# A change to a kernel

A Trainium2 kernel in Tile for eight cores. Each change is traced through the code before it is run; then its result is given, and at the end why.

## The inputs

From the reference program:

~~~python
kernel_name = 'mk_adj_preln_d1_adj_r2_c908dc'
_drawn_inputs = setup_float32
def setup_float32(seed: int=0):
    np.random.seed(seed)
    _w = jnp.asarray
    def _rec_inputs():
        import jax
        import jax.numpy as jnp
        _gk = jax.random.key(0)
        x = -8.776e-05 + 1 * jax.random.normal(jax.random.fold_in(_gk, 1), (10000, 128), jnp.float32)
        _a = jax.random.bernoulli(jax.random.fold_in(_gk, 2), 0.0002, (10000, 10000))
        _a = jnp.logical_or(_a, jnp.eye(10000, dtype=bool))
        _af = _a.astype(jnp.float32)
        _af = _af * jax.random.uniform(jax.random.fold_in(_gk, 3), (10000, 10000), jnp.float32, 0.05, 1)
        adj = _af
        return (x, adj)
    x, adj = _rec_inputs()
    def _L0_gnn_setup():
        import jax, jax.numpy as jnp
        import numpy as np
        N_USER = 10000
        N_ITEM = 10000
        HID = 128
        key = jax.random.key(0)
        k1, k2, k3, k4, k5, k6, k7 = jax.random.split(key, 7)
        scale = 1.0 / np.sqrt(HID)
        return {'user_feat': jax.random.normal(k1, (N_USER, HID), dtype=jnp.float32), 'item_feat': jax.random.normal(k2, (N_ITEM, HID), dtype=jnp.float32), 'adj': jax.random.uniform(k3, (N_USER, N_ITEM), dtype=jnp.float32), 'W_item': jax.random.uniform(k4, (HID, HID), dtype=jnp.float32, minval=-scale, maxval=scale), 'b_item': jax.random.uniform(k5, (HID,), dtype=jnp.float32, minval=-scale, maxval=scale), 'W_user': jax.random.uniform(k6, (HID, HID), dtype=jnp.float32, minval=-scale, maxval=scale), 'b_user': jax.random.uniform(k7, (HID,), dtype=jnp.float32, minval=-scale, maxval=scale)}
    _L0_gnn_all = _L0_gnn_setup()
    _L0_gnn_in = {k: v for k, v in _L0_gnn_all.items() if k in ('item_feat', 'W_item', 'b_item', 'W_user', 'b_user')}
    del _L0_gnn_all
    return {'x': x, 'adj': adj, 'L0_gnn_item_feat': _L0_gnn_in['item_feat'], 'L0_gnn_W_item': _L0_gnn_in['W_item'], 'L0_gnn_b_item': _L0_gnn_in['b_item'], 'L0_gnn_W_user': _L0_gnn_in['W_user'], 'L0_gnn_b_user': _L0_gnn_in['b_user']}
def setup_float32(seed=0):
    import zlib
    import numpy as np
    out = dict(_drawn_inputs(seed))
    spreads = {}
    factors = {}
    for name, (base, spread) in spreads.items():
        noise = np.random.default_rng([zlib.crc32(name.encode()), seed]).standard_normal(out[name].shape)
        drawn = base * np.exp(spread * noise) if base else spread * noise
        out[name] = jnp.asarray(drawn.astype(out[name].dtype))
    for name, factor in factors.items():
        out[name] = (out[name] * factor).astype(out[name].dtype)
    return out
def setup_inputs():
    return {k: jnp.asarray(v).astype(jnp.bfloat16) for k, v in setup_float32(0).items()}
~~~

## The kernel

This version passes the check below.

~~~python
from concourse import bass, mybir, masks
from concourse.libnrt import CoreAddress, get_dma_mask_from_physical
from concourse.replica_groups import logical_to_physical_core_id
BF = mybir.dt.bfloat16
F32 = mybir.dt.float32
U32 = mybir.dt.uint32
AF = mybir.ActivationFunctionType
OP = mybir.AluOpType
E = mybir.EngineType
GROUP = [list(range(8))]
P = 128
R0 = 1152
R = 1264
NT = 10
SEQ = [0, 1, 2, 3, 4, 5, 8, 9, 6, 7]
NNAT = 6
LAST_SPLIT = [(20, 30), (30, 36), (36, 40)]
def input_shard_spec():
    return {"L0_gnn_item_feat": (("core_b", "hbm"), None)}
def peer(arm, rank):
    phys = logical_to_physical_core_id(arm.logical - arm.logical % 8 + rank, arm.node_id_4)
    to = CoreAddress.from_physical(phys)
    same = phys == arm.pa.phys
    return to, (0xFFFF if same else get_dma_mask_from_physical(arm.pa.phys, phys))
def kernel(tc, ins, outs):
    nc = tc.nc
    adj, x, out = ins["adj"], ins["x"], outs[0]
    feat = ins["L0_gnn_item_feat"]
    pid = nc.sync.partition_id()
    with (
        tc.sbuf_pool(name="const", bufs=1) as cp,
        tc.sbuf_pool(name="tr", bufs=6) as trp,
        tc.psum_pool(name="ps", bufs=2) as psp,
        tc.psum_pool(name="pso", bufs=4) as pso,
        tc.manual_schedule(engines={E.SP, E.DVE, E.Activation, E.PE}),
    ):
        fl = cp.tile([P, 10, 2 * P], BF, name="fl")
        wi = cp.tile([P, P], BF, name="wi")
        wu = cp.tile([P, P], BF, name="wu")
        bias = cp.tile([P, P], BF, name="bias")
        bi = cp.tile([P, P], BF, name="bi")
        ident = cp.tile([P, P], BF, name="ident")
        ones = cp.tile([P, P], BF, name="ones")
        eps = cp.tile([P, 1], F32, name="eps")
        xs = cp.tile([P, NT, P], BF, name="xs")
        natl = [cp.tile([P, 4, 64 * (b - a)], BF, name=f"natl{a}") for a, b in LAST_SPLIT]
        nat = [cp.tile([P, 4, 1280], BF, name=f"nat{i}") for i in range(NNAT)]
        nc.scalar.dma_start(out=fl[:, 0:5, :], in_=feat[0:1280, :].rearrange("(q p e) f -> p q (e f)", p=P, e=2))
        nc.scalar.dma_start(out=wi[:], in_=ins["L0_gnn_W_item"][:, :])
        nc.scalar.dma_start(out=fl[:, 5:9, :], in_=feat[1280:2304, :].rearrange("(q p e) f -> p q (e f)", p=P, e=2))
        masks.make_identity(nc, ident[:])
        nc.vector.memset(ones[:], 0.0)
        nc.vector.memset(ones[0:1, :], 1.0)
        nc.vector.memset(eps[:], 1e-5)
        warm = cp.tile([P, 1], F32, name="warm")
        nc.vector.memset(fl[96:128, 9, :], 0.0)
        nc.vector.memset(bias[:], 0.0)
        nc.vector.memset(xs[:, 8:10, :], 0.0)
        nc.scalar.dma_start(out=fl[0:98, 9, :], in_=feat[2304:2500, :].rearrange("(p e) f -> p (e f)", e=2))
        nc.scalar.dma_start(out=bi[:], in_=ins["L0_gnn_b_item"][:].rearrange("(o f) -> o f", o=1).broadcast_to([P, P]))
        nc.scalar.activation(warm[:], eps[:], AF.Sqrt)
        nc.gpsimd.dma_start(out=bias[0:1, :], in_=ins["L0_gnn_b_user"][:].rearrange("(o f) -> o f", o=1))
        nc.gpsimd.dma_start(out=wu[:], in_=ins["L0_gnn_W_user"][:, :])
        first = nc.s_assert_within(nc.sync.snap(R * pid - (R - R0) * ((pid + 7) // 8)), 0, 10000 - R,
                                   skip_runtime_bounds_check_because="partition_id is in range(8)")
        def x_load():
            nc.sync.dma_start(out=xs[:, 0:8, :].rearrange("p (s e) f -> p s (e f)", e=2),
                              in_=x[bass.ds(first, 1024), :].rearrange("(s p e) f -> p s (e f)", p=P, e=2))
            nc.sync.dma_start(out=xs[0:120, 8:10, :].rearrange("p e f -> p (e f)"),
                              in_=x[bass.ds(first + 1024, 240), :].rearrange("(p e) f -> p (e f)", e=2))
        nrag = cp.tile([P, 2, 2560], BF, name="nrag")
        nc.gpsimd.memset(nrag[:].bitcast(U32), 0)
        nc.gpsimd.memset(natl[-1][:, :, 2500 - 64 * LAST_SPLIT[-1][0]:], 0.0)
        for i in range(1, NNAT, 2):
            nc.gpsimd.memset(nat[i][:, :, 1220:1280], 0.0)
        pwarm = psp.tile([P, 4, P], F32, name="ph")
        for k in range(28):
            nc.tensor.matmul(pwarm[:, 0, :], lhsT=ones[:], rhs=ones[:], start=True, stop=True)
        wT = cp.tile([P, 2, P], BF, name="wT")
        pw = psp.tile([P, 4, P], BF, name="ptr")
        nc.tensor.transpose(pw[:, 0, :], wi[:], ident[:])
        nc.scalar.copy(wT[:, 0, :], pw[:, 0, :])
        hl = cp.tile([P, 20, P], BF, name="hl")
        fT = cp.tile([P, 20, P], BF, name="fT")
        flv = fl[:].rearrange("p q (e f) -> p (q e) f", e=2)
        hcopies = []
        pts = {}
        def f_transposes(g):
            pts[g] = psp.tile([P, 4, P], BF, name="ptr")
            for k in range(4):
                nc.tensor.transpose(pts[g][:, k, :], flv[:, 4 * g + k, :], ident[:])
            nc.scalar.copy(fT[:, 4 * g:4 * g + 4, :], pts[g][:])
        f_transposes(0)
        for g in range(5):
            if g < 4:
                f_transposes(g + 1)
            ph = psp.tile([P, 4, P], F32, name="ph")
            for k in range(4):
                u = 4 * g + k
                nc.tensor.matmul(ph[:, k, :], lhsT=fT[:, u, :], rhs=wT[:, 0, :], start=True, stop=True)
            hcopies.append(nc.vector.tensor_tensor(hl[:, 4 * g:4 * g + 4, :], ph[:],
                                                   bi[:].rearrange("p (o f) -> p o f", o=1).broadcast_to([P, 4, P]),
                                                   OP.add))
        hs = [cp.tile([P, 4, 10 * P], BF, name=f"hs{i}") for i in range(2)]
        every = cp.tile([P, 7, 5, 2 * P], BF, name="every")
        osb = cp.tile([P, NT, P], BF, name="osb")
        uT = cp.tile([P, NT, P], BF, name="uT")
        un = cp.tile([P, NT, P], BF, name="un")
        st = cp.tile([P, NT, 6], F32, name="st")
        mv = cp.tile([P, NT, 2], F32, name="mv")
        rstd = cp.tile([P, NT], F32, name="rstd")
        nmr = cp.tile([P, NT], F32, name="nmr")
        def user_branch():
            for t in range(NT):
                nc.vector.bn_stats(st[:, t, :], xs[:, t, :])
            for t in range(NT):
                nc.vector.bn_aggr(mv[:, t, :], st[:, t, :])
            nc.scalar.activation(rstd[:], mv[:, :, 1], AF.Sqrt, bias=eps[:], scale=1.0)
            nc.vector.reciprocal(rstd[:], rstd[:])
            nc.vector.scalar_tensor_tensor(nmr[:], mv[:, :, 0], -1.0, rstd[:], OP.mult, OP.mult)
            for t in range(NT):
                nc.scalar.activation(un[:, t, :], xs[:, t, :], AF.Identity, bias=nmr[:, t:t + 1],
                                     scale=rstd[:, t:t + 1])
        def user_transposes():
            pw = psp.tile([P, 4, P], BF, name="ptr")
            nc.tensor.transpose(pw[:, 0, :], wu[:], ident[:])
            nc.scalar.copy(wT[:, 1, :], pw[:, 0, :])
            for t0 in range(0, NT, 4):
                n = min(4, NT - t0)
                pt = psp.tile([P, 4, P], BF, name="ptr")
                for k in range(n):
                    nc.tensor.transpose(pt[:, k, :], un[:, t0 + k, :], ident[:])
                nc.scalar.activation(uT[:, t0:t0 + n, :], pt[:, 0:n, :], AF.Relu)
        def hblk(q, e):
            o = (2 * (q % 20 // 4) + e) * P
            return hs[q // 20][:, q % 4, o:o + P]
        pos = {}
        def dep(later, earlier):
            tc.add_manual_dep(later.ins, earlier.ins.name,
                              mybir.DependencyInfo(mybir.DependencyClass.Sync, mybir.DependencyReason.DATA))
        gates = {(0, 1, 0): [4]}
        def load(t, hf):
            s, eo = t // 2, t % 2
            n = nat[(2 * SEQ.index(t) + hf) % NNAT]
            tr = trp.tile([P, 20, 4, 64], BF, name="tr")
            parts = [(20 * hf, 20 * hf + 20, n)]
            if t == SEQ[-1] and hf == 1:
                parts = [(qa, qb, natl[i]) for i, (qa, qb) in enumerate(LAST_SPLIT)]
            for qa, qb, n in parts:
                w = min(64 * qb, 2500) - 64 * qa
                rows = adj[bass.ds(first + 256 * s, 256 if s < 4 else 192), :]
                rows = rows.rearrange("(m e) (a j) -> e m a j", e=2, a=4)[eo][:, :, 64 * qa:64 * qa + w]
                for bl in range(4 if s < 4 else 3):
                    d = nc.sync.dma_start(out=n[:, bl, 0:w],
                                          in_=rows[32 * bl:32 * bl + 32].rearrange("r a j -> a r j"),
                                          **({"cond": pid > 0} if s == 4 and bl == 2 else {}))
                    for h in gates.get((t, hf, bl), []):
                        dep(d, hcopies[h])
                ql = qa - 20 * hf
                nq = qb - qa
                nbl = 4 if s < 4 else 3
                nc.vector.transpose(
                    tr[:, ql:ql + nq, 0:nbl].bitcast(U32).rearrange("p q b r -> p b q r"),
                    n[:, 0:nbl, 0:64 * nq].bitcast(U32).rearrange("p b (q r) -> p b q r", r=32))
                if s == 4:
                    nc.vector.transpose(
                        tr[:, ql:ql + nq, 3].bitcast(U32),
                        nrag[:, eo, 64 * qa:64 * qb].bitcast(U32).rearrange("p (q r) -> p q r", r=32))
            return tr
        def ragged_load():
            rows = adj[bass.ds(first + 1216, 48), :].rearrange("(m e) (a j) -> a m e j", e=2, a=4)
            for a in range(4):
                nc.sync.dma_start(out=nrag[32 * a:32 * a + 24, :, 0:2500], in_=rows[a], cond=pid > 0)
        def mms(t, hf, tr):
            if hf == 0:
                pos[t] = pso.tile([P, P], F32, name="po")
            po = pos[t][:]
            for ql in range(20):
                q = hf * 20 + ql
                trv = tr[:, ql, :, :].rearrange("p b (r e) -> p (b r) e", e=2)
                for e in range(2):
                    nc.tensor.matmul(po, lhsT=trv[:, :, e], rhs=hblk(q, e), start=(q == 0 and e == 0), stop=False)
            if hf == 1 and t > 0:
                umm(t)
        def umm(t):
            nc.tensor.matmul(pos[t][:], lhsT=uT[:, t, :], rhs=wT[:, 1, :], start=False, stop=False)
            nc.tensor.matmul(pos[t][:], lhsT=ones[:], rhs=bias[:], start=False, stop=True)
        with tc.collective(replica_groups=GROUP, shared_outs=[hs[0][:], hs[1][:], every[:]], sems=7) as cc:
            for arm in tc.SwitchCoreId([E.Pool], n=128):
                me = arm.logical % 8
                k = me % 4
                for hf in range(2):
                    xf = []
                    for i in range(4):
                        dsts = []
                        for r in range(me - k, me - k + 4):
                            to, m = peer(arm, r)
                            assert m == 0xFFFF
                            dsts.append(bass.Dst(hs[hf][32 * k:32 * k + 32, i, :], rid=to.rid, pnc=to.pnc,
                                                 write_sem=cc.sems[hf].sem))
                        src = hl[32 * i:32 * i + 32, 10 * hf:10 * hf + 10, :].rearrange("p u f -> p (u f)")
                        xf.append(bass.RemoteDMATransfer(dma_engine_mask=0xF << (4 * i), srcs=[src], dsts=dsts))
                    cc.remote_dma_fused(xf)
            for hf in range(2):
                cc.wait_inc(cc.sems[hf], 64, acquire=[hs[hf][:]])
            def epi(t):
                nc.vector.scalar_tensor_tensor(osb[:, t, :], pos.pop(t)[:], 0.0, xs[:, t, :], OP.max, OP.add)
                s = t // 2
                last = s == SEQ[-1] // 2
                if t % 2 == 0 and not last:
                    return
                t0 = t if last else t - 1
                sem = cc.sems[2 + s]
                n = P if s < 4 else 120
                r0 = 256 * s
                r1 = min(r0 + 256, R0)
                own = out[r0:r1, :].rearrange("(p e) f -> p (e f)", e=2)
                dst = out[R0:, :].rearrange("(k i) f -> i k f", k=7)[r0:r0 + 2 * n]
                dst = dst.rearrange("(p e) k f -> p k (e f)", e=2)
                mine = osb[0:(r1 - r0) // 2, 2 * s:2 * s + 2, :].rearrange("p e f -> p (e f)")
                theirs = every[0:n, :, s, :]
                for arm in tc.SwitchCoreId([E.Pool], n=128):
                    me = arm.logical % 8
                    total = sum(bin(peer(arm, r)[1]).count("1") for r in range(1, 8))
                    if me > 0:
                        to, m = peer(arm, 0)
                        cc.remote_dma(every[0:n, me - 1, s, P * (t0 % 2):P * (t % 2 + 1)],
                                      osb[0:n, t0:t + 1, :].rearrange("p e f -> p (e f)"),
                                      remote_sem=sem, pid=to.pnc, routing_id=to.rid, dma_engine_mask=m)
                    elif not last:
                        nc.gpsimd.dma_start(out=own, in_=mine)
                        cc.wait_inc(sem, total, acquire=[every[:, :, s, :]])
                        nc.gpsimd.dma_start(out=dst, in_=theirs)
                    elif t % 2 == 1:
                        cc.wait_inc(sem, total * 2, acquire=[every[:, :, s, :]])
                if last and t % 2 == 1:
                    for arm in tc.SwitchCoreId([E.SP], n=128):
                        if arm.logical % 8 == 0:
                            nc.sync.dma_start(out=own, in_=mine)
                            nc.sync.dma_start(out=dst, in_=theirs)
            due = {}
            for i, t in enumerate(SEQ[:-1]):
                due.setdefault(2 * i + 2 + max(0, 3 - i), []).append(t)
            trs = [load(0, 0)]
            x_load()
            trs.append(load(0, 1))
            user_branch()
            mms(0, 0, trs[0])
            mms(0, 1, trs[1])
            user_transposes()
            umm(0)
            for i in range(2, 2 * NT):
                if i == 9:
                    ragged_load()
                tr = load(SEQ[i // 2], i % 2)
                mms(SEQ[i // 2], i % 2, tr)
                for t in due.get(i, []):
                    epi(t)
            epi(SEQ[-1])
~~~

## The check

Each version is built for the chip and then run in the instruction-level simulator with its race detector on. The run must end, and the outputs must be finite and agree with the reference within bounds. A version can fail by a data race, a semaphore race, a deadlock, NaN or inf, wrong values, a read of memory that it has not written, or a refusal by the build. The simulator fills memory that was never written with NaN and refuses most reads of bytes that still belong to an earlier tile. Tile gives a tile its slot at its first write; tiles of one tag take their slots in the order in which the code first writes them, while other ready work may be reordered; a deadlock over slots is found when the kernel is built.

## Change 1, to the kernel above

~~~diff
--- before.py
+++ after.py
@@ -9,12 +9,12 @@
 E = mybir.EngineType
 GROUP = [list(range(8))]
 P = 128
-R0 = 1152
-R = 1264
+R0 = 1208
+R = 1256
 NT = 10
-SEQ = [0, 1, 2, 3, 4, 5, 8, 9, 6, 7]
+SEQ = [0, 1, 8, 9, 2, 3, 4, 5, 6, 7]
 NNAT = 6
-LAST_SPLIT = [(20, 30), (30, 36), (36, 40)]
+LAST_SPLIT = [(20, 32), (32, 40)]
 def input_shard_spec():
     return {"L0_gnn_item_feat": (("core_b", "hbm"), None)}
 def peer(arm, rank):
@@ -26,7 +26,6 @@
     nc = tc.nc
     adj, x, out = ins["adj"], ins["x"], outs[0]
     feat = ins["L0_gnn_item_feat"]
-    pid = nc.sync.partition_id()
     with (
         tc.sbuf_pool(name="const", bufs=1) as cp,
         tc.sbuf_pool(name="tr", bufs=6) as trp,
@@ -45,9 +44,12 @@
         xs = cp.tile([P, NT, P], BF, name="xs")
         natl = [cp.tile([P, 4, 64 * (b - a)], BF, name=f"natl{a}") for a, b in LAST_SPLIT]
         nat = [cp.tile([P, 4, 1280], BF, name=f"nat{i}") for i in range(NNAT)]
-        nc.scalar.dma_start(out=fl[:, 0:5, :], in_=feat[0:1280, :].rearrange("(q p e) f -> p q (e f)", p=P, e=2))
+        nc.sync.dma_start(out=fl[:, 0:5, :], in_=feat[0:1280, :].rearrange("(q p e) f -> p q (e f)", p=P, e=2))
         nc.scalar.dma_start(out=wi[:], in_=ins["L0_gnn_W_item"][:, :])
         nc.scalar.dma_start(out=fl[:, 5:9, :], in_=feat[1280:2304, :].rearrange("(q p e) f -> p q (e f)", p=P, e=2))
+        pid = nc.sync.partition_id()
+        first = nc.s_assert_within(nc.sync.snap(R * pid - (R - R0) * ((pid + 7) // 8)), 0, 10000 - R,
+                                   skip_runtime_bounds_check_because="partition_id is in range(8)")
         masks.make_identity(nc, ident[:])
         nc.vector.memset(ones[:], 0.0)
         nc.vector.memset(ones[0:1, :], 1.0)
@@ -57,17 +59,15 @@
         nc.vector.memset(bias[:], 0.0)
         nc.vector.memset(xs[:, 8:10, :], 0.0)
         nc.scalar.dma_start(out=fl[0:98, 9, :], in_=feat[2304:2500, :].rearrange("(p e) f -> p (e f)", e=2))
+        nc.scalar.activation(warm[:], eps[:], AF.Sqrt)
         nc.scalar.dma_start(out=bi[:], in_=ins["L0_gnn_b_item"][:].rearrange("(o f) -> o f", o=1).broadcast_to([P, P]))
-        nc.scalar.activation(warm[:], eps[:], AF.Sqrt)
         nc.gpsimd.dma_start(out=bias[0:1, :], in_=ins["L0_gnn_b_user"][:].rearrange("(o f) -> o f", o=1))
         nc.gpsimd.dma_start(out=wu[:], in_=ins["L0_gnn_W_user"][:, :])
-        first = nc.s_assert_within(nc.sync.snap(R * pid - (R - R0) * ((pid + 7) // 8)), 0, 10000 - R,
-                                   skip_runtime_bounds_check_because="partition_id is in range(8)")
         def x_load():
             nc.sync.dma_start(out=xs[:, 0:8, :].rearrange("p (s e) f -> p s (e f)", e=2),
                               in_=x[bass.ds(first, 1024), :].rearrange("(s p e) f -> p s (e f)", p=P, e=2))
-            nc.sync.dma_start(out=xs[0:120, 8:10, :].rearrange("p e f -> p (e f)"),
-                              in_=x[bass.ds(first + 1024, 240), :].rearrange("(p e) f -> p (e f)", e=2))
+            nc.sync.dma_start(out=xs[0:116, 8:10, :].rearrange("p e f -> p (e f)"),
+                              in_=x[bass.ds(first + 1024, 232), :].rearrange("(p e) f -> p (e f)", e=2))
         nrag = cp.tile([P, 2, 2560], BF, name="nrag")
         nc.gpsimd.memset(nrag[:].bitcast(U32), 0)
         nc.gpsimd.memset(natl[-1][:, :, 2500 - 64 * LAST_SPLIT[-1][0]:], 0.0)
@@ -152,25 +152,26 @@
                 rows = rows.rearrange("(m e) (a j) -> e m a j", e=2, a=4)[eo][:, :, 64 * qa:64 * qa + w]
                 for bl in range(4 if s < 4 else 3):
                     d = nc.sync.dma_start(out=n[:, bl, 0:w],
-                                          in_=rows[32 * bl:32 * bl + 32].rearrange("r a j -> a r j"),
-                                          **({"cond": pid > 0} if s == 4 and bl == 2 else {}))
+                                          in_=rows[32 * bl:32 * bl + 32].rearrange("r a j -> a r j"))
                     for h in gates.get((t, hf, bl), []):
                         dep(d, hcopies[h])
                 ql = qa - 20 * hf
                 nq = qb - qa
                 nbl = 4 if s < 4 else 3
-                nc.vector.transpose(
-                    tr[:, ql:ql + nq, 0:nbl].bitcast(U32).rearrange("p q b r -> p b q r"),
-                    n[:, 0:nbl, 0:64 * nq].bitcast(U32).rearrange("p b (q r) -> p b q r", r=32))
+                i = 2 * SEQ.index(t) + hf
+                for b0, b1 in ([(0, nbl)] if i < 2 * NT - 3 else [(k, k + 1) for k in range(nbl)]):
+                    nc.vector.transpose(
+                        tr[:, ql:ql + nq, b0:b1].bitcast(U32).rearrange("p q b r -> p b q r"),
+                        n[:, b0:b1, 0:64 * nq].bitcast(U32).rearrange("p b (q r) -> p b q r", r=32))
                 if s == 4:
                     nc.vector.transpose(
                         tr[:, ql:ql + nq, 3].bitcast(U32),
                         nrag[:, eo, 64 * qa:64 * qb].bitcast(U32).rearrange("p (q r) -> p q r", r=32))
             return tr
         def ragged_load():
-            rows = adj[bass.ds(first + 1216, 48), :].rearrange("(m e) (a j) -> a m e j", e=2, a=4)
+            rows = adj[bass.ds(first + 1216, 40), :].rearrange("(m e) (a j) -> a m e j", e=2, a=4)
             for a in range(4):
-                nc.sync.dma_start(out=nrag[32 * a:32 * a + 24, :, 0:2500], in_=rows[a], cond=pid > 0)
+                nc.sync.dma_start(out=nrag[32 * a:32 * a + 20, :, 0:2500], in_=rows[a], cond=pid > 0)
         def mms(t, hf, tr):
             if hf == 0:
                 pos[t] = pso.tile([P, P], F32, name="po")
@@ -211,7 +212,7 @@
                     return
                 t0 = t if last else t - 1
                 sem = cc.sems[2 + s]
-                n = P if s < 4 else 120
+                n = P if s < 4 else 116
                 r0 = 256 * s
                 r1 = min(r0 + 256, R0)
                 own = out[r0:r1, :].rearrange("(p e) f -> p (e f)", e=2)
@@ -250,7 +251,7 @@
             user_transposes()
             umm(0)
             for i in range(2, 2 * NT):
-                if i == 9:
+                if i == 3:
                     ragged_load()
                 tr = load(SEQ[i // 2], i % 2)
                 mms(SEQ[i // 2], i % 2, tr)
~~~

### Trace

1. The diff, hunk by hunk.
 - Constants: `R0` 1152→1208, `R` 1264→1256, `SEQ` puts t = 8, 9 third and fourth, `LAST_SPLIT` becomes two parts, which resizes the `natl` tiles.
 - `pid` moves from the top into the pool scope, and `first` moves up beside it.
 - The first `fl` load goes from ACT's queue to SP's.
 - The `warm` activation and the `bi` load swap places on ACT.
 - `x_load`: the tail is 232 rows into 116 partitions of `xs`.
 - `load`: the `cond` on block 2 of s = 4 goes; late DVE transposes are cut per block into `tr`.
 - `ragged_load`: 40 rows, 20 partitions per quadrant of `nrag`.
 - `epi`: `n` is 116 for s = 4, touching `osb`, `every` and `out`.
 - `ragged_load()` is called at i = 3 instead of 9.

2. Row partition. `R * pid - (R - R0) * ((pid + 7) // 8)` has R − R0 = 48. pid 0 gives 0, pid 1 gives 1208, pid 4 gives 4976, pid 7 gives 8744. The upper bound is 10000 − 1256 = 8744, met exactly. The total 1208 + 7·1256 = 10000 covers every row once.

3. Do any reads leave `adj` or `x`? For pid 7, s = 4 reads 8744 + 1024 = 9768 to 9960. `ragged_load` reads 9960 to 10000. `x_load` reads 9768 to 10000. All are in bounds.

4. Does core 0 mishandle the tail? It owns 0..1207. Block 2 of s = 4 reads rows 1152..1215, now unconditionally, and all exist in `adj`. Only rows up to 1207 are stored: `r1 = min(1280, 1208)`, so `own` has 184 rows, 92 partitions, and `mine` is `osb[0:92, 8:10]`. The old `cond` would have dropped rows 1152..1207, so its removal is required by the new `R0`. The eight extra rows are computed and never stored.

5. Do 20 ragged partitions fit the tile? Blocks 0..2 cover 192 rows, to 1216, and the remaining 40 rows are m = 0..19 for each parity. `nrag[32 * a:32 * a + 20, :, 0:2500]` matches `rows[a]` of shape (20, 2, 2500). Partitions 20..31 of each quadrant and columns 2500..2559 come from `nc.gpsimd.memset(nrag[:].bitcast(U32), 0)`. Core 0 skips the load and reads zeros, all written.

6. Does `nrag` arrive before its first reader? i = 4 is now the first trip with t = 8 (SEQ index 2). The call at i = 3 stands before `load(8, 0)` in program order, so Tile records the read after both the memset and the DMAs. The memset is on Pool ahead of the collective, so SP waiting on it cannot wait on anything of SP's own. Leaving the call at 9 would have been wrong; 3 is right.

7. Slots of `nat`. i = 0..5 use nat[0]..nat[5], i = 6 reuses nat[0]. t = 8 takes nat[4] and nat[5], t = 9 nat[0] and nat[1], with blocks 0..2 only, and the transpose reads `0:nbl` with nbl = 3. A half with hf = 1 always lands in an odd slot, whose columns 1220..1279 were zeroed; its loads write 1220 columns. The last trip, i = 19, uses `natl`: widths 768 and 512. The zero starts at 2500 − 64·32 = 452, and the second load's w is 2500 − 2048 = 452. No gap remains.

8. The split transposes. `i` is local to `load`; the comprehension's `i` and `k` have their own scopes, and the outer loop's `i` is another function's. The split applies for i ≥ 17: i = 17 (t = 6, hf 1), 18 and 19 (t = 7), all with s = 3, so nbl = 4. Blocks (0,1), (1,2), (2,3), (3,4) cover everything that `mms` reads. Each is a U32 transpose of whole 32-wide blocks from SBUF to SBUF, the same operand layout with one block. For i = 19, `ql` is 0 and 12, `nq` 12 and 8, filling 20. The DVE gets no new operand kind.

9. PSUM slots of `po`. There are 4 and `due` goes by position: t = 0 at trip 5, t = 1 at 6, t = 8 at 7, t = 9 at 8, t = 2 at 10, t = 3 at 12, 4 at 14, 5 at 16, 6 at 18. The fifth `po` is first written at trip 8, when slot 0 was released by the epilogue at 5; the sixth at 10, after 6. Timing by position is that of the old order, so no cycle arises.

10. Epilogue order. epi(0) returns, epi(1) sends s = 0, epi(8) returns since 8 is even and s ≠ 3, epi(9) sends s = 4, then s = 1, 2 and finally t = 6, 7. Each s has `cc.sems[2 + s]`, indices 2..6 of 7. Every core follows the same order on Pool, and core 0's wait for s = 4 meets sends whose senders wait for no later step of core 0. Could an increment satisfy another wait? No: one semaphore per s, one wait of `total`, or `total * 2` for s = 3.

11. Shapes with n = 116. Remote write `every[0:116, me - 1, 4, 0:256]` from `osb[0:116, 8:10]`. `dst` is `out[1208:]` as (7, 1256), rows 1024..1255 = 232, 116 partitions by two. Store and wait match. Does 116 partitions upset the engine split? The earlier 120 is no multiple of 16 either, and `assert m == 0xFFFF` shows that cores of one half send with all 16 engines. The count waited for is the mask's bits, independent of n. How the remote call divides 116 partitions is not printed; the Trainium skill does not say for that call.

12. `xs` tail: `nc.vector.memset(xs[:, 8:10, :], 0.0)` writes all 128 partitions before the DMA to 0:116, so `bn_stats` and `un` read finite values. Partitions 116..127 have variance 0 plus eps, which is finite.

13. The queue moves. SP's `fl` load writes `fl[:, 0:5, :]`; ACT writes 5:9 and `[0:98, 9]`, disjoint from it. The PE transposes wait through Tile. The gate on `hcopies[4]` makes SP wait for a DVE op whose SP input was issued earlier, so no loop. `warm` reads `eps`, memset by DVE earlier in the code. `pid` is used only by SP, and defined before `first` and before `cond=pid > 0`.

14. Weighing: the riskiest new access is the earlier `nrag` read by t = 8, closed by `if i == 3: ragged_load()` before trip 4. The row arithmetic closes exactly at 10000. The residue is the unseen handling of 116 partitions by the remote send. The forecast is a pass.

Verdict before the run: it passes the check (chance of passing: 85 in 100).

### Result

The version passed the check.

## Why change 1 passed

A near version read memory that it had not written, or went out of bounds:

~~~text
concourse.bass_interp.WorkerFailure: Worker process crashed during simulation: 1 (exit code 1)
Worker 1 raised RuntimeError: Attempt to read data for sbuf tensor nat4_123 (id: 21) accessed memory that's partially uninitialized
~~~

From that version to this one:

~~~diff
--- before.py
+++ after.py
@@ -10,6 +10,6 @@
 GROUP = [list(range(8))]
 P = 128
-R0 = 1152
-R = 1264
+R0 = 1208
+R = 1256
 NT = 10
 SEQ = [0, 1, 8, 9, 2, 3, 4, 5, 6, 7]
@@ -67,6 +67,6 @@
             nc.sync.dma_start(out=xs[:, 0:8, :].rearrange("p (s e) f -> p s (e f)", e=2),
                               in_=x[bass.ds(first, 1024), :].rearrange("(s p e) f -> p s (e f)", p=P, e=2))
-            nc.sync.dma_start(out=xs[0:120, 8:10, :].rearrange("p e f -> p (e f)"),
-                              in_=x[bass.ds(first + 1024, 240), :].rearrange("(p e) f -> p (e f)", e=2))
+            nc.sync.dma_start(out=xs[0:116, 8:10, :].rearrange("p e f -> p (e f)"),
+                              in_=x[bass.ds(first + 1024, 232), :].rearrange("(p e) f -> p (e f)", e=2))
         nrag = cp.tile([P, 2, 2560], BF, name="nrag")
         nc.gpsimd.memset(nrag[:].bitcast(U32), 0)
@@ -153,6 +153,5 @@
                 for bl in range(4 if s < 4 else 3):
                     d = nc.sync.dma_start(out=n[:, bl, 0:w],
-                                          in_=rows[32 * bl:32 * bl + 32].rearrange("r a j -> a r j"),
-                                          **({"cond": pid > 0} if s == 4 and bl == 2 else {}))
+                                          in_=rows[32 * bl:32 * bl + 32].rearrange("r a j -> a r j"))
                     for h in gates.get((t, hf, bl), []):
                         dep(d, hcopies[h])
@@ -171,7 +170,7 @@
             return tr
         def ragged_load():
-            rows = adj[bass.ds(first + 1216, 48), :].rearrange("(m e) (a j) -> a m e j", e=2, a=4)
+            rows = adj[bass.ds(first + 1216, 40), :].rearrange("(m e) (a j) -> a m e j", e=2, a=4)
             for a in range(4):
-                nc.sync.dma_start(out=nrag[32 * a:32 * a + 24, :, 0:2500], in_=rows[a], cond=pid > 0)
+                nc.sync.dma_start(out=nrag[32 * a:32 * a + 20, :, 0:2500], in_=rows[a], cond=pid > 0)
         def mms(t, hf, tr):
             if hf == 0:
@@ -214,5 +213,5 @@
                 t0 = t if last else t - 1
                 sem = cc.sems[2 + s]
-                n = P if s < 4 else 120
+                n = P if s < 4 else 116
                 r0 = 256 * s
                 r1 = min(r0 + 256, R0)
~~~

The easiest break was `nat[4]`. With `SEQ = [0, 1, 8, 9, ...]`, t = 8 is at index 2, so `nat[(2 * SEQ.index(t) + hf) % NNAT]` gives `nat[4]` and `nat[5]`, each on its first use. No earlier trip has written them, and the Pool memset covers only columns 1220..1279 of the odd tiles. The transpose reads `n[:, 0:nbl, ...]` with nbl = 3, so all three blocks must have been written on every core.

The near version kept `{"cond": pid > 0} if s == 4 and bl == 2`. Core 0 skipped block 2, and the read stopped on `nat4_123` as "partially uninitialized". The passing change drops the `cond`, so `n[:, bl, 0:w]` is written for blocks 0..2 on all cores. Core 0's rows 1152..1215 exist in `adj`.

In the kernel before the change t = 8 and t = 9 stood at indices 6 and 7, trips 12 to 15, slots `nat[0]` to `nat[3]`, all written by earlier trips. The skipped block there held older, finite bytes, and core 0 stored only rows below 1152.

The deciding rule, that a DVE transpose's read of never-written bytes is refused, comes from the check's description and the message.

The trace in hindsight. Steps 4 and 7 together hold the decision: step 4 shows the `cond` had to go, step 7 puts t = 8 on `nat[4]` and `nat[5]`. Step 7's count makes these first uses, but the trace never concludes that a skipped block there would be unwritten; it gives the new `R0` as the reason, and step 14 names `nrag` as riskiest instead.

Step 13 is false in "a DVE op whose SP input was issued earlier": `hcopies[4]` uses units 16..19, `fl` q 8 and 9, loaded on ACT. SP's `fl[:, 0:5, :]` feeds units 0..9. No loop still holds, since that SP load is issued first.

The other recounted numbers stand. Step 11's doubt about 116 partitions in the remote send rested on unprinted code; the simulator pass settles it for the check, not for a chip.

To carry over. When tiles are reordered across rotating buffers, recompute which buffer a conditionally loaded tile gets and check whether earlier trips had already written, through the same tile, the part that some core skips.
